# A change to a kernel

A Trainium2 kernel in raw Bass. Each change is traced through the code before it is run; then its result is given, and at the end why.

## The inputs

From the reference program:

~~~python
kernel_name = 'mk_flamingo_gated_d1_seqx_r4_a3a7af'
~~~

The reference program's inputs, by name, type and shape:

~~~text
x: float32 [16, 256, 256]
ctx_1024: float32 [16, 256, 256]
g_xattn: float32 [1]
g_ffn: float32 [1]
L0_xattn_wq: float32 [256, 256]
L0_xattn_wk: float32 [256, 256]
L0_xattn_wv: float32 [256, 256]
L0_ffn_Wg: float32 [8, 256]
L0_ffn_W1: float32 [8, 704, 256]
L0_ffn_W2: float32 [8, 704, 256]
L0_ffn_W3: float32 [8, 256, 704]
~~~

## The kernel

This version passes the check below. Parts that the changes do not touch are left out, as marked.

~~~python
from contextlib import ExitStack
import numpy as np
import concourse.bass as bass
from concourse import mybir
ALU = mybir.AluOpType
ACT = mybir.ActivationFunctionType
F32 = mybir.dt.float32
BF16 = mybir.dt.bfloat16
F16 = mybir.dt.float16
I32 = mybir.dt.int32
U32 = mybir.dt.uint32
AX_X = mybir.AxisListType.X
P = 128
EPS = 1e-5
TOP_K = 2
ONE = 1 << 23
XN_EXP = 11
def gated_cross_attention_and_experts(nc, x, ctxT, g_xattn, g_ffn, wqT, wkT, wv, WgT, W1T, W2T, W3T, out):
    B, S, D = x.shape
    E = WgT.shape[1]
    H = W3T.shape[0]
    T = B * S
    KD = D // P
    KT = S // P
    NT = T // P
    KF = H // P
    HL = H - KF * P
    KH = KF + 1
    KM = 2 * KF + 1
    HM = KF * P
    N2 = 2 * P
    HB = H // 2
    HEAD = 31
    ROW = D + 16
    W_AT, ID_AT = D, D + E
    RING = 10
    REGION = T + P
    MOE_TILES = (TOP_K * T + E * (P - 1)) // P
    BANK = 512
    ARENA = 6656
    COUNTED = 8
    COUNT_STEP = 13
    ROWS = 3
    PAIRS = 32
    SINGLES = MOE_TILES - 2 * PAIRS
    SLOTS = PAIRS + SINGLES
    EARLY = 8
    LATE_PAIRS = PAIRS - EARLY
    LATE = 2 * LATE_PAIRS + SINGLES
    AT_STEP = {2: 0, 3: 1, 5: 2, 6: 3, 8: 4, 9: 5, 11: 6, 12: 7, 14: 8, 15: 9}
    AT_PAIR = {0: 10, 1: 11, 2: 12, 3: 13, 4: 14, 5: 15}
    IN_STEPS = len(AT_STEP)
    STEP_OF = {m: n for n, m in AT_STEP.items()}
    assert S == KT * P and D == KD * P and KT == 2 and KD == 2 and E == 8 and HB <= BANK and B % 2 == 0
    assert HL == P // 2 and KM * P == 2 * H and RING % 2 == 0
    assert E * 2 == B
    assert EARLY * N2 <= TOP_K * S * COUNTED - E * (N2 - 1) and len(AT_PAIR) + 2 <= EARLY
    assert 2 * (LATE_PAIRS + SINGLES) >= LATE + E - 1 and PAIRS == 4 * EARLY and EARLY == 8
    PARTS = [(0, 0), (1, 0), (0, 1)]
    CONSTS = 2
    UNROLL = 8
# ... lines 62 to 68 left out
    xs = nc.dram_tensor("rows_by_expert", (E * REGION, ROW), F32, kind="Internal").ap()
    with ExitStack() as ctx:
        def sb(name, shape, dt=F32):
            return ctx.enter_context(nc.sbuf_tensor(name, shape, dt))
        def sem(name):
            return ctx.enter_context(nc.semaphore(name))
        psum = ctx.enter_context(nc.psum_tensor("psum", [P, 8, BANK], F32))
        bank = [psum[:, i, :] for i in range(8)]
        arena = ctx.enter_context(nc.sbuf_tensor("arena", [P, ARENA], F32))
        def carve(at, shape, rows=P):
            n = int(np.prod(shape))
            assert at + n <= ARENA
            names = " ".join("abcd"[:len(shape)])
            flat = arena[0:rows, at:at + n]
            if len(shape) == 1:
                return flat
            return flat.rearrange(f"p ({names}) -> p {names}", **dict(zip("abcd", shape)))
# ... lines 86 to 102 left out
        before = sb("before", [P, P], BF16)
# ... lines 104 to 108 left out
        iota_t = sb("iota_t", [1, LATE], I32)
        upto = sb("upto", [P, E, E])
        zrow = sb("zrow", [P, ROW])
        gates = sb("gates", [P, 2])
        tanh_g = sb("tanh_g", [P, 2])
        silu_first = sb("silu_first", [P, 2])
        xa = sb("xa", [P, RING * KT, D])
        xn2r = sb("xn2r", [P, ROWS, KT, ROW])
        xn2f = carve(0, [KT, D])
        ctx_s = carve(1024, [2, KD, S])
        stats = sb("stats", [P, 2, KT, 6])
        mv1 = sb("mv1", [P, 2, KT, 2])
        mv2 = sb("mv2", [P, 2, KT, 2])
        var_eps = sb("var_eps", [P, 2, 2 * KT])
        rstd = sb("rstd", [P, 2, 2 * KT])
        shift = sb("shift", [P, 2, KT])
        wq_mean = sb("wq_mean", [P, KD])
        x_t = carve(3072, [KD, S])
        z_s = carve(3584, [KD, S])
        v_s = carve(4096, [2, KT, D])
        nmax = sb("nmax", [P, KT])
        nbias = sb("nbias", [P, 2, KT])
        probs = carve(5120, [KT, S])
        sums = sb("sums", [P, 2, KT])
        rsum = sb("rsum", [P, KT])
        probs_t = carve(5632, [KT, S])
        x2_t = carve(6144, [KD, S])
        top8 = sb("top8", [P, KT, 8])
        idx8 = sb("idx8", [P, KT, 8], U32)
        hot = sb("hot", [P, KT, TOP_K, E])
        mask = sb("mask", [P, KT, E], BF16)
# ... lines 140 to 156 left out
        row_i = sb("row_i", [1, MOE_TILES], I32)
        def x_at(m):
            return KT * (m % RING)
        def spare_room(at, shape, dt=F32):
            n = int(np.prod(shape))
            assert at + n <= KH * D
            flat = w3_in[0:1].rearrange("p k d -> p (k d)")[:, at:at + n]
            if dt != F32:
                flat = flat.bitcast(dt)
            return flat if len(shape) == 1 else flat.rearrange("p (a b) -> p a b", b=shape[1])
# ... lines 167 to 186 left out
        hid_p = [carve(3072 + KH * N2, [2 * H]).bitcast(F16),
                 w12_in[:].rearrange("p a c h -> p (a c h)")[:, 4 * D:4 * D + 2 * H].bitcast(F16)]
        xg = xa[:].rearrange("p t d -> p (t d)")[:, x_at(6) * D:x_at(6) * D + 4 * ROW].rearrange("p (k h d) -> p k h d", k=2, h=2)
        meta = xg[:, :, :, D:ROW]
        wsum = sb("wsum", [P, 8])
# ... lines 192 to 202 left out
        s_w3 = sem("s_w3")
        s_sq = sem("s_sq")
        s_ssq = sem("s_ssq")
        s_half = sem("s_half")
        s_scale = sem("s_scale")
        s_hi12 = sem("s_hi12")
        s_hi3 = sem("s_hi3")
        s_lo12 = sem("s_lo12")
        s_lo3 = sem("s_lo3")
        s_wg_sum = sem("s_wg_sum")
        s_wg = sem("s_wg")
        s_pool = sem("s_pool")
        s_x2st = [sem(f"s_x2st{k}") for k in range(2)]
        s_xf = sem("s_xf")
        s_xh = sem("s_xh")
        s_shift = sem("s_shift")
        s_dummy = sem("s_dummy")
        s_x = [sem(f"s_x_{k}") for k in range(RING)]
        s_ctx = [sem(f"s_ctx{k}") for k in range(2)]
        s_st1 = sem("s_st1")
        s_st2 = sem("s_st2")
        s_mv1 = sem("s_mv1")
        s_mv2 = sem("s_mv2")
        s_ve = sem("s_ve")
        s_rstd = sem("s_rstd")
        s_xn2 = sem("s_xn2")
        s_t1 = sem("s_t1")
        s_t1_copied = sem("s_t1_copied")
        s_z = sem("s_z")
        s_z_copied = sem("s_z_copied")
        s_v = sem("s_v")
# ... lines 234 to 243 left out
        s_t2 = sem("s_t2")
        s_t2_copied = sem("s_t2_copied")
        s_rt = sem("s_rt")
        s_rcopy = sem("s_rcopy")
# ... lines 248 to 303 left out
        def pair(i):
            return not isinstance(i, int) or i < PAIRS
        def tiles(i, k4):
            if pair(i):
                return [(2 * i + h, i, 2 * k4 + h) for h in range(2)]
            return [(PAIRS + i, (PAIRS + i) // 2, (PAIRS + i) % 8)]
        def landed(i, j):
            if pair(i):
                return 32 * j + 32
            return 16 * PAIRS + 16 * ((i - PAIRS) // 2 + 1)
        def at_least(eng, s, v):
            if not (isinstance(v, int) and v <= 0):
                eng.wait_ge(s, v)
        def wait_alone(eng, s, v):
            if not isinstance(v, int):
                v = eng.to_reg(v)
                eng.wait_ge(s_const, CONSTS)
                eng.wait_ge(s, v)
            elif v > 0:
                eng.wait_ge(s, v)
        def live(m):
            return 0 <= m < B
        def half_of(m):
            return STEP_OF[m] % 2 if m < IN_STEPS else m % 2
        def rstd_made(m):
            return STEP_OF[m] + 2 if m < IN_STEPS else STEP_OF[IN_STEPS - 1] + 2 + m - IN_STEPS + 1
        def alone(m):
            return m >= IN_STEPS or STEP_OF[m] - 1 not in AT_STEP
        def take_experts(eng, held, expert, i, n):
            eng.load(held[UNROLL - n:], e_i[0:1, bass.ds(i, n)])
            for u in range(n):
                expert[u] = eng.snap(held[UNROLL - n + u], min_val=0, max_val=E - 1)
        def over_slots(eng, step, take=lambda i, n: None, planned=lambda: None):
            def written(a, b):
                for i in range(a, b):
                    step(i, i // 2, i % 4, i % UNROLL, lambda m: 0 <= m < SLOTS)
# ... lines 340 to 353 left out
        def _(sp):
            def load_x(m):
                if m >= RING:
                    sp.wait_ge(s_xn2, m - RING + 1)
                    sp.wait_ge(s_x2st[m % 2], 16 * ((m - RING) // 2 + 1))
                sp.dma_start(xa[:, x_at(m):x_at(m) + KT, :], x_v[m]).then_inc(s_x[m % RING], 16)
            def load_ctx(m):
                at_least(sp, s_v, m - 1)
                sp.dma_start(ctx_s[:, m % 2], ctx_v[m]).then_inc(s_ctx[m % 2], 16)
            def load_w12(m):
                at_least(sp, s_lo12, m - 1)
                if m % 2 == 0:
                    sp.dma_start(w12_in[:, 0], W1_v[:, :, m // 2, :]).then_inc(s_w12[0], 16)
                else:
                    sp.dma_start(w12_in[:, 1, :, 0:HL], W2_v[:, :, m // 2, HM:H]).then_inc(s_w12[1], 16)
                    sp.dma_start(w12_in[:, 1, :, HL:H], W2_v[:, :, m // 2, 0:HM]).then_inc(s_w12[1], 16)
            def load_w3(e):
                at_least(sp, s_lo3, e)
                sp.dma_start(w3_in[:, 0:KF, :], W3_v[:, :, e, :]).then_inc(s_w3, 16)
                for half in range(2):
                    sp.dma_start(w3_in[half * HL:(half + 1) * HL, KF, :], W3_w[:, e, :]).then_inc(s_w3, 16)
# ... lines 375 to 390 left out
            load_w3(0)
            load_w12(1)
            for m in range(B):
                if live(m + 4):
                    load_x(m + 4)
                if live(m + 2):
                    load_ctx(m + 2)
                    load_w12(m + 2)
                if m % 2 == 1 and live(m + 1):
                    load_w3((m + 1) // 2)
            sp.wait_ge(s_map, 1)
            for k in range(2):
                sp.wait_ge(s_scat[k], 16 * KT * TOP_K * ((COUNTED + 1 - k) // 2))
                sp.wait_ge(s_x2st[k], 16 * (5 - k))
            sp.wait_ge(s_xn2, 9)
            pad_at = [sp.alloc_register(f"pad_at_{e}") for e in range(E)]
            def pads():
                sp.wait_ge(s_pad_at, 1)
                sp.load(pad_at, pad_i[0:1, :])
                for e in range(E):
                    at = sp.snap(pad_at[e], min_val=e * REGION, max_val=e * REGION + T)
                    sp.dma_start(xs[bass.ds(at, P), :], zrow[:]).then_inc(s_pad, 16)
            def all_rows():
                for k in range(2):
                    sp.wait_ge(s_scat[k], 16 * KT * TOP_K * (B // 2))
                sp.wait_ge(s_pad, 16 * E)
                sp.wait_ge(s_map, 2)
            def moe_step(i, j, k4, u, on):
                k = k4 % 2
                if isinstance(i, int) and i == EARLY - 2:
                    pads()
                    all_rows()
                if on(i + 2):
                    wait_alone(sp, s_id, i + 1)
                    for h, (t, _, _) in enumerate(tiles(i + 2, (k4 + 2) % 4)):
                        at = sp.value_load(row_i[0:1, bass.ds(t, 1)], min_val=0, max_val=E * REGION - P)
                        sp.dma_start(xg[:, k, h, :], xs[bass.ds(at, P), :]).then_inc(s_row[k], 16)
# ... lines 428 to 431 left out
        def _(pool):
# ... lines 433 to 456 left out
            def deviations(n):
                k = n % 2
                a, b = (0 if n in AT_STEP else KT), (2 * KT if live(n + 1) else KT)
                if n in AT_STEP:
                    pool.wait_ge(s_mv2, AT_STEP[n] + 1)
                if live(n + 1):
                    pool.wait_ge(s_mv1, n + 2)
                    at_least(pool, s_exp, n)
                if n in AT_STEP:
                    at_least(pool, s_rcopy, AT_STEP[n] - (not alone(AT_STEP[n])))
                    ins = pool.tensor_scalar(var_eps[:, k, 0:KT], mv2[:, AT_STEP[n] % 2, :, 1], EPS, 2.0 ** (-2 * XN_EXP),
                                             ALU.add, ALU.mult)
                if live(n + 1):
                    ins = pool.tensor_scalar(var_eps[:, k, KT:2 * KT], mv1[:, 1 - k, :, 1], EPS, None, ALU.add)
                ins.then_inc(s_ve, 1)
                pool.wait_ge(s_ve, n + 2)
                pool.tensor_tensor(rstd[:, k, a:b], var_eps[:, k, a:b], neg_half[:, a:b], ALU.pow).then_inc(s_rstd, 1)
            def second_deviations(m):
                k = m % 2
                pool.wait_ge(s_mv2, m + 1)
                pool.wait_ge(s_rcopy, m - 1)
                pool.tensor_scalar(var_eps[:, k, 0:KT], mv2[:, k, :, 1], EPS, 2.0 ** (-2 * XN_EXP), ALU.add, ALU.mult).then_inc(s_ve, 1)
                pool.wait_ge(s_ve, rstd_made(m))
                pool.tensor_tensor(rstd[:, k, 0:KT], var_eps[:, k, 0:KT], neg_half[:, 0:KT], ALU.pow).then_inc(s_rstd, 1)
            def scatter(m):
                k = m % 2
                pool.wait_ge(s_slot, m + 1)
                pool.wait_ge(s_xn2, m + 1)
                for t in range(KT):
                    for c in range(TOP_K):
                        col = t * TOP_K + c
                        pool.indirect_dma_start(
                            out=xs[:, :], out_offset=bass.IndirectOffsetOnAxis(ap=slot_i[:, k, col:col + 1], axis=0),
                            in_=xn2r[:, m % ROWS, t, :], in_offset=None).then_inc(s_scat[k], 16)
            def low_rows(m):
                r = m % ROWS
                pool.wait_ge(s_xf, m + 1)
                pool.wait_ge(s_xh, m + 1)
                pool.tensor_copy(xn2r[:, r, :, ID_AT].bitcast(I32), token[:, KT * m:KT * m + KT])
                pool.tensor_tensor(xn2r[:, r, :, D // 2:D].bitcast(F16), xn2f,
                                   xn2r[:, r, :, 0:D // 2].bitcast(F16), ALU.subtract).then_inc(s_xn2, 1)
            for n in range(-1, B):
                deviations(n)
                if n - 2 in AT_STEP:
                    scatter(AT_STEP[n - 2])
                if n in AT_STEP:
                    low_rows(AT_STEP[n])
            scatter(IN_STEPS - 2)
            second_deviations(IN_STEPS)
            scatter(IN_STEPS - 1)
            low_rows(IN_STEPS)
            for k in range(2):
                pool.wait_ge(s_x2st[k], 16 * (B // 2))
            pool.wait_ge(s_dummy, 16)
            def add_rows(i, k4):
                for t, half, t8 in tiles(i, k4):
                    if t8 % 2 == 0:
                        if not (isinstance(t, int) and t == 0):
                            pool.wait_ge(s_add[1], 16 * half)
                    else:
                        pool.wait_ge(s_add[0], 16 * half + 16)
                    wait_alone(pool, s_y_copied, t + 1)
                    pool.indirect_dma_start(
                        out=out[:, :], out_offset=bass.IndirectOffsetOnAxis(ap=id_s[:, t8:t8 + 1], axis=0),
                        in_=y_s[:, t8 % 4, :], in_offset=None, compute_op=ALU.add).then_inc(s_add[t8 % 2], 16)
            for i in range(EARLY):
                if i + 1 in AT_PAIR:
                    second_deviations(AT_PAIR[i + 1])
                    low_rows(AT_PAIR[i + 1])
                if i in AT_PAIR:
                    scatter(AT_PAIR[i])
                add_rows(i, i % 4)
            with pool.Fori(EARLY // 4, PAIRS // 4) as q:
                for k4 in range(4):
                    add_rows(4 * q + k4, k4)
            for i in range(PAIRS, SLOTS):
                add_rows(i, i % 4)
        @block.scalar
        def _(act):
            act.wait_ge(s_qk, 1)
            act.activation(qk[:], z_ps, ACT.Copy).then_inc(s_qk_copied, 1)
            def gates_of_branches():
                act.wait_ge(s_gate, 32)
                act.activation(tanh_g[:], gates[:], ACT.Tanh).then_inc(s_tanh, 1)
                act.wait_ge(s_tanh, 1)
            def copy_probs(m):
                act.wait_ge(s_pt, m + 1)
                act.activation(probs_t, pt_ps, ACT.Copy).then_inc(s_pt_copied, 1)
            def norm_rows(m):
                act.wait_ge(s_shift, m + 1)
                at_least(act, s_xn2, m)
                for t in range(KT):
                    ins = act.activation(xn2f[:, t, :], xa[:, x_at(m) + t, :], ACT.Identity,
                                         scale=rstd[:, half_of(m), t:t + 1], bias=shift[:, m % 2, t:t + 1])
                ins.then_inc(s_xf, 1)
            def copy_rows(m, at=t2_ps):
                act.wait_ge(s_t2, m + 1)
                act.activation(x2_t, at, ACT.Copy).then_inc(s_t2_copied, 1)
            def store_rows(m):
                act.wait_ge(s_x2, m + 1)
                at_least(act, s_x2st[m % 2], 16 * (m // 2))
                act.dma_start(out_v[m], xa[:, x_at(m):x_at(m) + KT, :]).then_inc(s_x2st[m % 2], 16)
            def exponents(m):
                k = m % 2
                act.wait_ge(s_max, m + 1)
                for t in range(KT):
                    ins = act.activation(probs[:, t, :], sc_ps[:, t, :], ACT.Exp, bias=nbias[:, k, t:t + 1],
                                         scale=rstd[:, 1 - k, KT + t:KT + t + 1], accum_out=sums[:, k, t:t + 1])
                ins.then_inc(s_exp, 1)
            def squares(u):
                e = u // 2
                act.wait_ge(s_w12[u % 2], (1 + u % 2) * (16 * e + 16))
                at_least(act, s_ssq, u)
                ins = act.activation(w12[0][:, :, u * H:(u + 1) * H].bitcast(BF16), w12_in[:, u % 2], ACT.Square,
                                     accum_out=ssq[:, 0:1])
                if u % 2 == 1:
                    act.wait_ge(s_w3, 48 * e + 48)
                    ins = act.activation(w3[0][:, :, e * D:(e + 1) * D].bitcast(BF16), w3_in[:], ACT.Square,
                                         accum_out=ssq[:, 1:2])
                ins.then_inc(s_sq, 1)
            for n in range(-1, B):
                k, e = n % 2, n // 2
                if n == 0:
                    gates_of_branches()
                if live(n):
                    act.wait_ge(s_z, n + 1)
                    act.activation(z_s, z_ps, ACT.Copy).then_inc(s_z_copied, 1)
                    act.wait_ge(s_v, n + 1)
                    act.activation(v_s[:, k], v_ps, ACT.Copy, scale=tanh_g[:, 0:1]).then_inc(s_v_copied, 1)
                if n in AT_STEP:
                    copy_rows(AT_STEP[n])
                if live(n - 1):
                    copy_probs(n - 1)
                if n in AT_STEP:
                    norm_rows(AT_STEP[n])
                if live(n - 2):
                    store_rows(n - 2)
                if live(n):
                    act.wait_ge(s_scale, n + 1)
                    act.activation(w12[0][:, :, n * H:(n + 1) * H], w12_in[:, k], ACT.Copy,
                                   scale=w_scale[:, 0:1].bitcast(F32)).then_inc(s_hi12, 1)
                    exponents(n)
                if n == B - 1:
                    act.activation(silu_first[:], tanh_g[:], ACT.Silu)
                if live(n + 1):
                    act.wait_ge(s_t1, n + 2)
                    act.activation(x_t, t1_ps, ACT.Copy).then_inc(s_t1_copied, 1)
                if live(n) and k == 1:
                    act.activation(w3[0][:, :, e * D:(e + 1) * D], w3_in[:], ACT.Copy,
                                   scale=w_scale[:, 1:2].bitcast(F32)).then_inc(s_hi3, 1)
                if live(n + 1):
                    squares(n + 1)
            held = [act.alloc_register(f"expert_{u}") for u in range(UNROLL)]
            expert = {}
            def gate(i, u):
                act.wait_ge(s_g, i + 1)
                at_least(act, s_hmul, i)
                if pair(i):
                    act.activation(act_g[HL:P, KF * N2:KH * N2], gl_ps, ACT.Silu,
                                   scale=w_unscale[0:HL, 0, bass.ds(expert[u], 1)].bitcast(F32))
                    act.activation(act_g[:, 0:KF * N2], g_ps, ACT.Silu,
                                   scale=w_unscale[:, 0, bass.ds(expert[u], 1)].bitcast(F32)).then_inc(s_silu, 1)
                else:
                    act.activation(act_g[:, 0:H].rearrange("p (b h) -> p b h", b=2), g1_ps, ACT.Silu,
                                   scale=w_unscale[:, 0, bass.ds(expert[u], 1)].bitcast(F32)).then_inc(s_silu, 1)
            def copy_turned(i, k):
                n = N2 if pair(i) else P
                act.wait_ge(s_xt, i + 1)
                act.activation(xg_t[:, k, :, :, 0:n], xt_ps[:, :, :, 0:n], ACT.Copy).then_inc(s_xgt, 1)
            def high(i, k):
                if pair(i):
                    act.wait_ge(s_hmul, i + 1)
                    act.activation(hid_p[k][:, 0:KH * N2], hid, ACT.Copy).then_inc(s_hi, 1)
                else:
                    act.wait_ge(s_ht, i - PAIRS + 1)
                    act.activation(hid_p[k][:, 0:KH * P], ht_ps, ACT.Copy).then_inc(s_hi, 1)
            def copy_product(i, k4, h):
                t, half, t8 = tiles(i, k4)[h]
                act.wait_ge(s_y, t + 1)
                act.wait_ge(s_wsum, i + 1)
                if not (isinstance(t, int) and t < 4):
                    act.wait_ge(s_add[t8 % 2], 16 * (half - 1))
                act.activation(y_s[:, t8 % 4, :], y_ps[t8 % 2], ACT.Copy, scale=wsum[:, t8:t8 + 1]).then_inc(s_y_copied, 1)
            def moe_step(i, j, k4, u, on):
                k = k4 % 2
                at = i if isinstance(i, int) else None
                if at == 0:
                    copy_probs(B - 1)
                if on(i):
                    gate(i, u)
                if on(i - 2) and pair(i - 2):
                    copy_product(i - 2, (k4 - 2) % 4, 1)
                if at in AT_PAIR:
                    copy_rows(AT_PAIR[at], x10_ps)
                if on(i + 1):
                    copy_turned(i + 1, 1 - k)
                if on(i) and pair(i):
                    high(i, k)
                if at in AT_PAIR:
                    norm_rows(AT_PAIR[at])
                if at == 0:
                    store_rows(B - 2)
                    store_rows(B - 1)
                if on(i - 1):
                    copy_product(i - 1, (k4 - 1) % 4, 0)
                if on(i) and not pair(i):
                    high(i, k)
            act.wait_ge(s_unit, 1)
            act.wait_ge(s_map, 1)
            over_slots(act, moe_step, lambda i, n: take_experts(act, held, expert, i, n), lambda: act.wait_ge(s_map, 2))
        @block.tensor
        def _(pe):
            pe.wait_ge(s_wk, 16)
            pe.wait_ge(s_centred, 3)
            for i in range(KD):
# ... lines 672 to 676 left out
            def turn(dst, src, rows, cols, ident=ident):
                for c in range(cols):
                    for t in range(rows):
                        ins = pe.transpose(dst[:, c, t * P:(t + 1) * P], src[:, t, c * P:(c + 1) * P], ident[:])
                return ins
            def product(dst, left, right):
                for t in range(2):
                    for c in range(2):
                        ins = pe.matmul(dst[:, t, :], left[:, c, t * P:(t + 1) * P], right[:, c, :],
                                        start=(c == 0), stop=(c == 1))
                return ins
            def turn_probs(m):
                pe.wait_ge(s_exp, m + 1)
                at_least(pe, s_pt_copied, m)
                turn(pt_ps, probs, KT, KT).then_inc(s_pt, 1)
            def rank(m):
                pe.wait_ge(s_rcopy, m + 1)
                pe.wait_ge(s_seen1, m + 1)
                pe.matmul(rank_ps, before[:], mask[:].rearrange("p t e -> p (t e)"), start=True, stop=False)
                pe.matmul(rank_ps, ones[:], seen[:, m % 2].rearrange("p t e -> p (t e)"),
                          start=False, stop=True).then_inc(s_rank, 1)
            def values(m):
                pe.wait_ge(s_pt_copied, m + 1)
                pe.wait_ge(s_v_copied, m + 1)
                at_least(pe, s_x2, m)
                product(o_ps, probs_t, v_s[:, m % 2]).then_inc(s_pv, 1)
            def turn_rows(m, to=t2_ps):
                pe.wait_ge(s_x2, m + 1)
                at_least(pe, s_t2_copied, m)
                turn(to, xa[:, x_at(m):x_at(m) + KT, :], KT, KD).then_inc(s_t2, 1)
            def router(m):
                pe.wait_ge(s_t2_copied, m + 1)
                at_least(pe, s_rcopy, m)
                at_least(pe, s_place, m - (not alone(m)))
                if m < IN_STEPS:
                    pe.wait_ge(s_half, STEP_OF[m])
                pe.wait_ge(s_wg, 1)
                for t in range(KT):
                    for c in range(KD):
                        ins = pe.matmul(rt_ps[:, t * E:(t + 1) * E], x2_t[:, c, t * P:(t + 1) * P], wg_c[:, c, :],
                                        start=(c == 0), stop=(c == KD - 1))
                ins.then_inc(s_rt, 1)
            def count(m):
                pe.wait_ge(s_seen, m)
                pe.matmul(cnt_ps, ones[:], seen[:, m % 2, 0, :], start=True, stop=True).then_inc(s_cnt, 1)
            def weight_sum(u):
                pe.wait_ge(s_sq, u + 1)
                at_least(pe, s_half, u)
                w = 1 + u % 2
                pe.matmul(ssq_ps[:, 0:w], ones_f[:], ssq[:, 0:w], start=True, stop=True).then_inc(s_ssq, 1)
            for n in range(-1, B):
# ... lines 728 to 760 left out
                if live(n + 1):
                    m = n + 1
                    pe.wait_ge(s_x[m % RING], 16 * (m // RING) + 16)
                    at_least(pe, s_t1_copied, m)
                    turn(t1_ps, xa[:, x_at(m):x_at(m) + KT, :], KT, KD).then_inc(s_t1, 1)
            pe.wait_ge(s_lo12, 2 * E)
            pe.wait_ge(s_map, 1)
            def to_hidden(chunks, e, k):
                for j in chunks:
                    for q, w_part in enumerate((0, 1)):
                        for c in range(KD):
                            for x_part in range(2 - w_part):
                                ins = pe.matmul(flat_ps[:, j * N2:(j + 1) * N2], w12[w_part][:, c, bass.ds(e * (2 * H) + j * P, P)],
                                                xg_t[:, k, x_part, c, :], start=(q == 0 and c == 0 and x_part == 0),
                                                stop=(q == 1 and c == KD - 1))
                return ins
            def to_hidden_rows(dst, at, n, e, k):
                for q, (x_part, w_part) in enumerate(PARTS):
                    for c in range(KD):
                        ins = pe.matmul(dst, xg_t[:, k, x_part, c, 0:P], w12[w_part][:, c, bass.ds(e * (2 * H) + at, n)],
                                        start=(q == 0 and c == 0), stop=(q == len(PARTS) - 1 and c == KD - 1))
                return ins
            def turn_gathered(i, j, k):
                pe.wait_ge(s_row[k], landed(i, j))
                for half in range(2 if pair(i) else 1):
                    for h in range(2):
                        for c in range(KD):
                            at = h * (D // 2) + c * (P // 2)
                            ins = pe.transpose(xt_ps[:, h, c, half * P:(half + 1) * P],
                                               xg[:, k, half, at:at + P // 2].bitcast(F16), ident16[:])
                ins.then_inc(s_xt, 1)
            def turn_hidden(i):
                pe.wait_ge(s_hmul, i + 1)
                for c in range(KH):
                    at = P + c * P if c < KF else 0
                    ins = pe.transpose(ht_ps[:, c * P:(c + 1) * P], hid[:, at:at + P], ident[:])
                ins.then_inc(s_ht, 1)
            def to_output(i, k4, h, e):
                n = N2 if pair(i) else P
                t, _, t8 = tiles(i, k4)[h]
                pe.wait_ge(s_lo, i + 1)
                at_least(pe, s_y_copied, t)
                parts = [(c, 0, c) for c in range(KH)] + [(c, 1, c) for c in range(KH)] + [(KH + c, 0, c) for c in range(KF)]
                for q, (c, w_part, r) in enumerate(parts):
                    ins = pe.matmul(y_ps[t8 % 2], hid_p[k4 % 2][:, c * n + h * P:c * n + (h + 1) * P],
                                    w3[w_part][:, r, bass.ds(e * D, D)], start=(q == 0), stop=(q == len(parts) - 1))
                ins.then_inc(s_y, 1)
# ... lines 808 to 812 left out
            def take(i, n):
                for u in range(2):
                    pe.reg_mov(earlier[u], held[UNROLL - 2 + u])
                    expert[u - 2] = pe.snap(earlier[u], min_val=0, max_val=E - 1)
                take_experts(pe, held, expert, i, n)
            def moe_step(i, j, k4, u, on):
                k = k4 % 2
                at = i if isinstance(i, int) else None
                if on(i):
# ... lines 822 to 834 left out
                    else:
                        to_hidden_rows(g1_ps[:, 0, 0:HL], HM, HL, expert[u], k)
                        to_hidden_rows(g1_ps[:, 0, HL:HB], 0, HB - HL, expert[u], k)
                        to_hidden_rows(g1_ps[:, 1, :], HB - HL, HB, expert[u], k).then_inc(s_g, 1)
                    if at is not None and at - 1 in AT_PAIR:
                        rank(AT_PAIR[at - 1])
                        if AT_PAIR[at - 1] == B - 1:
                            count(B)
                if on(i - 2) and pair(i - 2):
                    to_output(i - 2, (k4 - 2) % 4, 1, expert[u - 2])
                if on(i):
                    at_least(pe, s_hmul, i)
                    if at == 0:
                        to_hidden(range(KH, KM - 1), expert[u], k)
                        pe.wait_ge(s_x2, B)
                        to_hidden(range(KM - 1, KM), expert[u], k).then_inc(s_u, 1)
                        rank(IN_STEPS - 1)
                    elif pair(i):
                        to_hidden(range(KH, KM), expert[u], k).then_inc(s_u, 1)
                    else:
                        for b in range(2):
                            ins = to_hidden_rows(u1_ps[:, b, :], H + b * HB, HB, expert[u], k)
                        ins.then_inc(s_u, 1)
                    if at in AT_PAIR:
                        pe.wait_ge(s_silu, i + 1)
                        turn_rows(AT_PAIR[at], x10_ps)
                if on(i + 1):
                    if at == -1:
# ... lines 863 to 865 left out
                if on(i - 1):
                    if at == 1:
                        pe.wait_ge(s_lo3, E)
                    to_output(i - 1, (k4 - 1) % 4, 0, expert[u - 1])
                if at in AT_PAIR:
                    router(AT_PAIR[at])
                if on(i) and not pair(i):
                    turn_hidden(i)
            over_slots(pe, moe_step, take, lambda: pe.wait_ge(s_map, 2))
        @block.vector
        def _(dve):
            dve.wait_ge(s_const, CONSTS)
            def scales(half_exp, ssq_at, scale_at, s_h, s_s, n):
                dve.tensor_scalar(half_exp, ssq_at.bitcast(I32), 24, None, ALU.logical_shift_right).then_inc(s_h, 1)
                dve.wait_ge(s_h, n + 1)
                dve.tensor_scalar(scale_at, half_exp, -float(ONE), 203.0 * ONE, ALU.mult, ALU.add).then_inc(s_s, 1)
            def unscale(dst, half_exp, less):
                return dve.tensor_scalar(dst, half_exp, float(ONE), float((51 - less) * ONE), ALU.mult, ALU.add)
            def centre_router():
                dve.wait_ge(s_wg_sum, 1)
                for c in range(KD):
                    ins = dve.scalar_tensor_tensor(out=wg_c[:, c, :], in0=wg_sum_ps, scalar=-1.0 / D, in1=wg_s[:, c, :],
                                                   op0=ALU.mult, op1=ALU.add)
                ins.then_inc(s_wg, 1)
            def lo12(u):
                e, k = u // 2, u % 2
                dve.wait_ge(s_hi12, u + 1)
                for c in range(KD):
                    ins = dve.scalar_tensor_tensor(out=w12[1][:, c, u * H:(u + 1) * H], in0=w12_in[:, k, c],
                                                   scalar=w_scale[:, 0:1].bitcast(F32), in1=w12[0][:, c, u * H:(u + 1) * H],
                                                   op0=ALU.mult, op1=ALU.subtract)
                ins.then_inc(s_lo12, 1)
            def lo3(e):
                dve.wait_ge(s_hi3, e + 1)
                dve.scalar_tensor_tensor(out=w3[1][:, :, e * D:(e + 1) * D], in0=w3_in[:], scalar=w_scale[:, 1:2].bitcast(F32),
                                         in1=w3[0][:, :, e * D:(e + 1) * D], op0=ALU.mult, op1=ALU.subtract).then_inc(s_lo3, 1)
            def centre():
                dve.wait_ge(s_wq, 16)
                dve.tensor_reduce(wq_mean[:], wq_t, AX_X, ALU.add).then_inc(s_centred, 1)
                dve.wait_ge(s_centred, 1)
                dve.tensor_scalar(wq_mean[:], wq_mean[:], 1.0 / D, None, ALU.mult).then_inc(s_centred, 1)
                dve.wait_ge(s_centred, 2)
                for c in range(KD):
                    ins = dve.tensor_scalar(wq_t[:, c, :], wq_t[:, c, :], wq_mean[:, c:c + 1], None, ALU.subtract)
                ins.then_inc(s_centred, 1)
            def first_moments(m):
                k = m % 2
                dve.wait_ge(s_x[m % RING], 16 * (m // RING) + 16)
                at_least(dve, s_mv1, m)
                for t in range(KT):
                    ins = dve.bn_stats(stats[:, 0, t, :], xa[:, x_at(m) + t, :])
                ins.then_inc(s_st1, 1)
                dve.wait_ge(s_st1, m + 1)
                at_least(dve, s_rstd, m - 1)
                for t in range(KT):
                    ins = dve.bn_aggr(mv1[:, k, t, :], stats[:, 0, t, :])
                ins.then_inc(s_mv1, 1)
            def high_rows(m):
                k = m % 2
                h = half_of(m)
                dve.wait_ge(s_rstd, rstd_made(m))
                dve.scalar_tensor_tensor(out=shift[:, k, :], in0=mv2[:, k, :, 0], scalar=-1.0, in1=rstd[:, h, 0:KT],
                                         op0=ALU.mult, op1=ALU.mult).then_inc(s_shift, 1)
                if m >= ROWS:
                    dve.wait_ge(s_scat[(m - ROWS) % 2], 16 * KT * TOP_K * ((m - ROWS) // 2 + 1))
                for t in range(KT):
                    ins = dve.tensor_scalar(xn2r[:, m % ROWS, t, 0:D // 2].bitcast(F16), xa[:, x_at(m) + t, :], mv2[:, k, t, 0:1],
                                            rstd[:, h, t:t + 1], ALU.subtract, ALU.mult)
                ins.then_inc(s_xh, 1)
            def slots(m):
                k = m % 2
                dve.wait_ge(s_rank, m + 1)
                dve.tensor_tensor(place[:], rank_ps.rearrange("p (t e) -> p t e", t=KT),
                                  region_of[:].unsqueeze(1).to_broadcast([P, KT, E]), ALU.add).then_inc(s_place, 1)
                dve.wait_ge(s_place, m + 1)
                dve.tensor_tensor(placed[:], hot[:], place[:].unsqueeze(2).to_broadcast([P, KT, TOP_K, E]),
                                  ALU.mult).then_inc(s_placed, 1)
                dve.wait_ge(s_placed, m + 1)
# ... lines 944 to 947 left out
            def maxima(m):
                dve.wait_ge(s_sc, m + 1)
                dve.tensor_reduce(nmax[:], sc_ps, AX_X, ALU.max, negate=True).then_inc(s_raw, 1)
                dve.wait_ge(s_raw, m + 1)
                dve.wait_ge(s_rstd, m + 1)
                dve.tensor_tensor(nbias[:, m % 2, :], nmax[:], rstd[:, 1 - m % 2, KT:2 * KT], ALU.mult).then_inc(s_max, 1)
            def residual(m):
                dve.wait_ge(s_exp, m + 1)
                dve.reciprocal(rsum[:], sums[:, m % 2, :]).then_inc(s_rsum, 1)
                dve.wait_ge(s_rsum, m + 1)
                dve.wait_ge(s_pv, m + 1)
                for t in range(KT):
                    x2 = xa[:, x_at(m) + t, :]
                    ins = dve.scalar_tensor_tensor(out=x2, in0=o_ps[:, t, :], scalar=rsum[:, t:t + 1], in1=x2,
                                                   op0=ALU.mult, op1=ALU.add)
                ins.then_inc(s_x2, 1)
            def second_moments(m):
                dve.wait_ge(s_x2, m + 1)
                at_least(dve, s_mv2, m)
                for t in range(KT):
                    ins = dve.bn_stats(stats[:, 1, t, :], xa[:, x_at(m) + t, :])
                ins.then_inc(s_st2, 1)
                dve.wait_ge(s_st2, m + 1)
                for t in range(KT):
                    ins = dve.bn_aggr(mv2[:, m % 2, t, :], stats[:, 1, t, :])
                ins.then_inc(s_mv2, 1)
            def choose(m):
# ... lines 975 to 992 left out
                dve.tensor_tensor(seen[:, k, 1, :], seen[:, k, 0, :], mask[:, 0, :], ALU.add).then_inc(s_seen1, 1)
                dve.wait_ge(s_rstd, rstd_made(m))
                for t in range(KT):
                    ins = dve.scalar_tensor_tensor(out=xn2r[:, m % ROWS, t, W_AT:W_AT + E], in0=rt_ps[:, t * E:(t + 1) * E],
                                                   scalar=rstd[:, half_of(m), t:t + 1], in1=mask[:, t, :], op0=ALU.mult, op1=ALU.mult)
                ins.then_inc(s_rcopy, 1)
                dve.wait_ge(s_seen1, m + 1)
                dve.tensor_tensor(seen[:, 1 - k, 0, :], seen[:, k, 1, :], mask[:, 1, :], ALU.add).then_inc(s_seen, 1)
            def units():
                dve.wait_ge(s_half, B)
                dve.wait_ge(s_tanh, 1)
                unscale(w_unscale[:, 0:2, :], halves[:, 0:2, :], XN_EXP)
                unscale(w_unscale[:, 2, :], halves[:, 2, :], XN_EXP)
                dve.tensor_scalar(h_unit[:, 0, :], halves[:, 0, :], -float(ONE), float((203 - HEAD) * ONE), ALU.mult, ALU.add)
                link(dve.tensor_scalar(h_unit[:, 1, :], halves[:, 0, :], float(ONE), float((51 + HEAD) * ONE), ALU.mult, ALU.add))
                link(dve.tensor_tensor(unscale_y[:], w_unscale[:, 1, :].bitcast(F32), w_unscale[:, 2, :].bitcast(F32), ALU.mult))
                dve.scalar_tensor_tensor(out=unscale_y[:], in0=unscale_y[:], scalar=tanh_g[:, 1:2], in1=h_unit[:, 1, :].bitcast(F32),
                                         op0=ALU.mult, op1=ALU.mult).then_inc(s_unit, 1)
            plan = [0]
            def link(ins):
                plan[0] += 1
                ins.then_inc(s_plan, 1)
                dve.wait_ge(s_plan, plan[0])
            def full_pairs():
# ... lines 1017 to 1032 left out
                dve.tensor_scalar(early_rows[:, :, 1], early_row, float(P), None, ALU.add).then_inc(s_map, 1)
                link(dve.tensor_tensor(done[:], ends[:, 0:E], ntile[:], ALU.subtract))
                dve.tensor_scalar(done[:], done[:], float(EARLY), None, ALU.min)
                link(dve.tensor_scalar(ends[:, 0:E], ends[:, 0:E], float(EARLY), None, ALU.min))
                link(dve.tensor_tensor(done[:], ends[:, 0:E], done[:], ALU.subtract))
            def pads():
                dve.tensor_tensor(pad_f[:], cnt_ps[0:1], region_of[0:1, :], ALU.add)
                link(dve.tensor_scalar(cnt_i[:], cnt_ps[0:1], float(P - 1), None, ALU.add))
                dve.tensor_copy(pad_i[:], pad_f[:]).then_inc(s_pad_at, 1)
                link(dve.tensor_scalar(ntile[:], cnt_i[:], P.bit_length() - 1, None, ALU.logical_shift_right))
                dve.tensor_scalar(late_half, iota_t[:], 1, None, ALU.logical_shift_right)
                link(dve.scalar_tensor_tensor(out=left[:], in0=done[:], scalar=-2.0, in1=ntile[:], op0=ALU.mult, op1=ALU.add))
                dve.tensor_scalar(late_slot, late_half, float(LATE_PAIRS), None, ALU.min)
                dve.scalar_tensor_tensor(out=late_odd, in0=late_half[:, 0:2 * LATE_PAIRS], scalar=-2.0, in1=iota_t[:, 0:2 * LATE_PAIRS],
                                         op0=ALU.mult, op1=ALU.add)
                link(dve.tensor_scalar(half_of_left[:], left[:], 1, None, ALU.logical_shift_right))
                link(dve.tensor_scalar(length[:, 0:E], half_of_left[:], 2.0, None, ALU.mult))
                link(dve.tensor_tensor(length[:, E:2 * E], left[:], length[:, 0:E], ALU.subtract))
            def other_slots():
                dve.scalar_tensor_tensor(out=begin[:, 0:E], in0=done[:], scalar=float(N2), in1=region_of[0:1, :], op0=ALU.mult, op1=ALU.add)
# ... lines 1053 to 1058 left out
                link(dve.tensor_reduce(ends[:], late_upto, AX_X, ALU.add))
                dve.tensor_tensor(gap[:, 0:2 * E - 1], begin[:, 1:2 * E], begin[:, 0:2 * E - 1], ALU.subtract)
                dve.tensor_scalar(real_pairs[:], ends[:, E - 1:E], 0.5, None, ALU.mult)
                link(dve.tensor_scalar(ends[:, E:2 * E], ends[:, E:2 * E], ends[:, E - 1:E], None, ALU.add))
                link(dve.scalar_tensor_tensor(out=gap[:, 0:2 * E - 1], in0=length[:, 0:2 * E - 1], scalar=-float(P), in1=gap[:, 0:2 * E - 1],
                                              op0=ALU.mult, op1=ALU.add))
                dve.tensor_scalar(late_over, late_slot, real_pairs[:, 0:1], 0.0, ALU.subtract, ALU.max)
                link(dve.scalar_tensor_tensor(out=late_odd, in0=late_slot[:, 0:2 * LATE_PAIRS], scalar=real_pairs[:, 0:1], in1=late_odd,
                                              op0=ALU.is_ge, op1=ALU.mult))
                link(dve.tensor_tensor(late_at, iota_t[:], late_over, ALU.subtract))
                link(dve.scalar_tensor_tensor(out=late_at[:, 0:2 * LATE_PAIRS], in0=late_odd, scalar=float(2 * LATE),
                                              in1=late_at[:, 0:2 * LATE_PAIRS], op0=ALU.mult, op1=ALU.add))
# ... lines 1071 to 1075 left out
                link(dve.tensor_reduce(late_row, late_past, AX_X, ALU.add))
                dve.tensor_tensor(late_e, late_e, late_over, ALU.subtract)
                link(dve.scalar_tensor_tensor(out=late_row, in0=late_at, scalar=float(P), in1=late_row, op0=ALU.mult, op1=ALU.add))
                dve.tensor_scalar(e_i[:, EARLY:PAIRS], late_e[:, 0:2 * LATE_PAIRS].rearrange("p (n h) -> p n h", h=2)[:, :, 0],
# ... lines 1080 to 1122 left out
            def weights_and_rows(i, j, k4, e):
                ts = tiles(i, k4)
                k, n, at = k4 % 2, len(ts), ts[0][2]
                dve.wait_ge(s_row[k], landed(i, j))
                if not (isinstance(i, int) and i < 4):
                    dve.wait_ge(s_y_copied, ts[-1][0] - 7)
                dve.tensor_scalar(wsum[:, at:at + n].unsqueeze(2), meta[:, k, 0:n, bass.ds(e, 1)], unscale_y[:, bass.ds(e, 1)], None,
                                  ALU.mult).then_inc(s_wsum, 1)
                if not (isinstance(i, int) and i < 4):
                    for t, half, t8 in ts:
                        dve.wait_ge(s_add[t8 % 2], 16 * (half - 3))
                dve.tensor_copy(id_s[:, at:at + n].unsqueeze(2), meta[:, k, 0:n, E:E + 1].bitcast(I32)).then_inc(s_id, 1)
            def mixed(i, e):
                dve.wait_ge(s_silu, i + 1)
                at_least(dve, s_lo, i)
                dve.scalar_tensor_tensor(out=hid[HL:P, KF * N2:KH * N2], in0=ul_ps, scalar=h_unit[HL:P, 0, bass.ds(e, 1)].bitcast(F32),
                                         in1=act_g[HL:P, KF * N2:KH * N2], op0=ALU.mult, op1=ALU.mult).then_inc(s_h5, 1)
# ... lines 1140 to 1153 left out
            def low(i, k):
                n = N2 if pair(i) else P
                full = hid if pair(i) else ht_ps
                dve.wait_ge(s_hi, i + 1)
                dve.tensor_tensor(hid_p[k][0:HL, KF * n:KH * n], full[HL:P, KF * n:KH * n], hid_p[k][HL:P, KF * n:KH * n], ALU.subtract)
                dve.tensor_tensor(hid_p[k][:, KH * n:KM * n], full[:, 0:KF * n], hid_p[k][:, 0:KF * n], ALU.subtract).then_inc(s_lo, 1)
            def moe_step(i, j, k4, u, on):
                k = k4 % 2
# ... lines 1162 to 1189 left out
def kernel(x, ctx_1024, g_xattn, g_ffn, L0_xattn_wq, L0_xattn_wk, L0_xattn_wv, L0_ffn_Wg, L0_ffn_W1, L0_ffn_W2, L0_ffn_W3):
# ... lines 1191 to 1208 left out
    for name, a in laid.items():
        a = np.ascontiguousarray(a)
        arrays[f"in_{name}"] = a
        args.append(nc.dram_tensor(f"in_{name}", a.shape, mybir.dt.from_np(a.dtype), kind="ExternalInput").ap())
    args.append(nc.dram_tensor("out_0", (x.shape[0] * x.shape[1] + P, x.shape[2]), F32, kind="ExternalOutput").ap())
# ... lines 1214 to 1217 left out
~~~

## The check

Each version is built for the chip and then run in the instruction-level simulator with its race detector on. The run must end, and the outputs must be finite and agree with the reference within bounds. A version can fail by a data race, a semaphore race, a deadlock, NaN or inf, wrong values, a read of memory that it has not written, or a refusal by the build. The simulator fills memory that was never written with NaN and refuses most reads of bytes that still belong to an earlier tile.

## Change 1, to the kernel above

~~~diff
--- before.py
+++ after.py
@@ -121,7 +121,6 @@
         mv2 = sb("mv2", [P, 2, KT, 2])
         var_eps = sb("var_eps", [P, 2, 2 * KT])
         rstd = sb("rstd", [P, 2, 2 * KT])
-        shift = sb("shift", [P, 2, KT])
         wq_mean = sb("wq_mean", [P, KD])
         x_t = carve(3072, [KD, S])
         z_s = carve(3584, [KD, S])
@@ -215,7 +214,6 @@
         s_x2st = [sem(f"s_x2st{k}") for k in range(2)]
         s_xf = sem("s_xf")
         s_xh = sem("s_xh")
-        s_shift = sem("s_shift")
         s_dummy = sem("s_dummy")
         s_x = [sem(f"s_x_{k}") for k in range(RING)]
         s_ctx = [sem(f"s_ctx{k}") for k in range(2)]
@@ -488,6 +486,13 @@
                         pool.indirect_dma_start(
                             out=xs[:, :], out_offset=bass.IndirectOffsetOnAxis(ap=slot_i[:, k, col:col + 1], axis=0),
                             in_=xn2r[:, m % ROWS, t, :], in_offset=None).then_inc(s_scat[k], 16)
+            def norm_rows(m):
+                pool.wait_ge(s_rstd, rstd_made(m))
+                at_least(pool, s_xn2, m)
+                for t in range(KT):
+                    ins = pool.tensor_scalar(xn2f[:, t, :], xa[:, x_at(m) + t, :], mv2[:, m % 2, t, 0:1],
+                                             rstd[:, half_of(m), t:t + 1], ALU.subtract, ALU.mult)
+                ins.then_inc(s_xf, 1)
             def low_rows(m):
                 r = m % ROWS
                 pool.wait_ge(s_xf, m + 1)
@@ -497,12 +502,15 @@
                                    xn2r[:, r, :, 0:D // 2].bitcast(F16), ALU.subtract).then_inc(s_xn2, 1)
             for n in range(-1, B):
                 deviations(n)
+                if n in AT_STEP:
+                    norm_rows(AT_STEP[n])
                 if n - 2 in AT_STEP:
                     scatter(AT_STEP[n - 2])
                 if n in AT_STEP:
                     low_rows(AT_STEP[n])
             scatter(IN_STEPS - 2)
             second_deviations(IN_STEPS)
+            norm_rows(IN_STEPS)
             scatter(IN_STEPS - 1)
             low_rows(IN_STEPS)
             for k in range(2):
@@ -522,6 +530,7 @@
             for i in range(EARLY):
                 if i + 1 in AT_PAIR:
                     second_deviations(AT_PAIR[i + 1])
+                    norm_rows(AT_PAIR[i + 1])
                     low_rows(AT_PAIR[i + 1])
                 if i in AT_PAIR:
                     scatter(AT_PAIR[i])
@@ -542,13 +551,6 @@
             def copy_probs(m):
                 act.wait_ge(s_pt, m + 1)
                 act.activation(probs_t, pt_ps, ACT.Copy).then_inc(s_pt_copied, 1)
-            def norm_rows(m):
-                act.wait_ge(s_shift, m + 1)
-                at_least(act, s_xn2, m)
-                for t in range(KT):
-                    ins = act.activation(xn2f[:, t, :], xa[:, x_at(m) + t, :], ACT.Identity,
-                                         scale=rstd[:, half_of(m), t:t + 1], bias=shift[:, m % 2, t:t + 1])
-                ins.then_inc(s_xf, 1)
             def copy_rows(m, at=t2_ps):
                 act.wait_ge(s_t2, m + 1)
                 act.activation(x2_t, at, ACT.Copy).then_inc(s_t2_copied, 1)
@@ -587,8 +589,6 @@
                     copy_rows(AT_STEP[n])
                 if live(n - 1):
                     copy_probs(n - 1)
-                if n in AT_STEP:
-                    norm_rows(AT_STEP[n])
                 if live(n - 2):
                     store_rows(n - 2)
                 if live(n):
@@ -652,8 +652,6 @@
                     copy_turned(i + 1, 1 - k)
                 if on(i) and pair(i):
                     high(i, k)
-                if at in AT_PAIR:
-                    norm_rows(AT_PAIR[at])
                 if at == 0:
                     store_rows(B - 2)
                     store_rows(B - 1)
@@ -924,8 +922,6 @@
                 k = m % 2
                 h = half_of(m)
                 dve.wait_ge(s_rstd, rstd_made(m))
-                dve.scalar_tensor_tensor(out=shift[:, k, :], in0=mv2[:, k, :, 0], scalar=-1.0, in1=rstd[:, h, 0:KT],
-                                         op0=ALU.mult, op1=ALU.mult).then_inc(s_shift, 1)
                 if m >= ROWS:
                     dve.wait_ge(s_scat[(m - ROWS) % 2], 16 * KT * TOP_K * ((m - ROWS) // 2 + 1))
                 for t in range(KT):
~~~

### Trace

1. Hunks, in order.
- Buffer `shift` and semaphore `s_shift` are deleted.
- Pool gains `norm_rows(m)`. It waits on `s_rstd` and `s_xn2`, reads `xa`, `mv2` and `rstd`, writes `xn2f`, and increments `s_xf`.
- Pool calls it after `deviations(n)` in the loop, after `second_deviations(IN_STEPS)`, and after `second_deviations(AT_PAIR[i + 1])`.
- ACT loses `norm_rows` and both its calls, with the waits on `s_shift` and `s_xn2`.
- DVE `high_rows` loses the `shift` instruction and its increment.

2. Deleted names. The printed users of `shift` and `s_shift` were the ACT function and the `high_rows` instruction, and both go. Parts of `choose`, `slots`, `full_pairs`, `other_slots`, `moe_step` and the DVE step loop are left out, so nothing more is claimed there. `s_xf` still has exactly one incrementing engine, now Pool.

3. Can the new wait `pool.wait_ge(s_rstd, rstd_made(m))` be met? `deviations(-1)` brings `s_rstd` to 1, and `deviations(n)` brings it to n+2.
- First trip: m=0 at n=2, `rstd_made(0)` = 4, reached by `deviations(2)` just before.
- Middle: m=4 at n=8, value 10, reached by `deviations(8)`.
- m=9 at n=15: value 17. For n=15 `live(16)` is false but 15 is in `AT_STEP`, so the increment exists.
- m=10: 15+2+1 = 18, from `second_deviations(10)`.
- Last: m=15 gives 23, from the sixth call, issued at i=4.

Each wait looks back on Pool's own queue, so none blocks for ever.

4. Does `at_least(pool, s_xn2, m)` hang? It needs `low_rows(m-1)`, which precedes on Pool in every case: `low_rows(0)` at n=2, `norm_rows(1)` at n=3; `low_rows(9)` at n=15, `norm_rows(10)` after it; `low_rows(14)` at i=3, `norm_rows(15)` at i=4. The same wait orders the overwrite of `xn2f` after its previous reader. `low_rows` then waits `s_xf >= m+1`, given by the `norm_rows(m)` call before it; `s_xh` comes from DVE `high_rows`, which depends on `s_rstd` and on a scatter three rows older. For m=3 that is `scatter(0)`, issued at n=4, before n=6. There is no cycle.

5. Same-engine visibility on Pool. The Trainium skill's GPSIMD page warns that consecutive Pool instructions are no barrier between the Q7 cores. `rstd` is written by the `ALU.pow` instruction with `.then_inc(s_rstd, 1)` and waited on before `norm_rows`. `xn2f` is incremented on `s_xf` by the last of the two `tensor_scalar` and waited on in `low_rows`. The first `tensor_scalar` writes another half of `xn2f`; every core works through its share in queue order, so completion of the second on all cores covers the first.

6. Is `xa` finished when Pool reads it? `residual(m)` writes it with `s_x2`; `second_moments(m)` waits `s_x2 >= m+1` and increments `s_mv2`; Pool has waited `s_mv2 >= m+1` in `deviations` or `second_deviations`. Is it overwritten too early? `load_x(m)` waits `s_xn2 >= m-RING+1`, and that increment follows `low_rows`, which waited for `s_xf`. `xg` begins at `x_at(6)*D` = 3072 and takes 4*272 = 1088 elements, to 4160, so it covers rows of m=6, 7 and 8; SP waits `s_xn2 >= 9`. These stay closed.

7. Is `rstd` overwritten under the new reader? The writers are Pool instructions issued after `low_rows(m)` has waited for `s_xf`, and the index matches: `half_of(m)` is `STEP_OF[m] % 2`, the `k` of `deviations`, for m < `IN_STEPS`, and `m % 2`, the `k` of `second_deviations`, for the later ones. DVE readers of columns `0:KT` remain behind the `s_rcopy` waits. Removing the ACT reader takes away a constraint only.

8. `mv2` gains a longer-lived reader. DVE `second_moments(m+2)` rewrites `mv2[:, m % 2]`, and prints no wait on `s_xf` or `s_xn2`. Can it overtake `norm_rows(m)`? Formerly Pool's read of `mv2` ended before `s_rstd` for m. Now it ends later. But `norm_rows(m)` completes before `low_rows(m)`, and the next Pool `rstd` is issued after that. So any DVE wait for `rstd_made(m+1)` closes it. For m=0: `high_rows(1)` waits 5, from `deviations(3)`, after `low_rows(0)` at n=2; `second_moments(2)` serves n=5. For m=8: `high_rows(9)` waits 17, past `low_rows(8)` at n=14. For m=10: `high_rows(11)` waits 19, from the call at i=0, after `low_rows(10)`. It is safe where `high_rows(m+1)` precedes `second_moments(m+2)` on DVE. The calling order is in the left-out lines; were `second_moments(m+2)` to come first, a data race would result. The printed lines do not show that.

9. ACT side. After the removal, `copy_probs` is followed by `store_rows`, which has its own `s_x2` wait. `exponents` waits `s_max`, `copy_rows` waits `s_t2`, `copy_product` waits `s_y`, `s_wsum` and `s_add`. No remaining ACT access took its order from `s_shift` or `s_xn2`: `copy_turned` goes through `s_xt`, thence `s_row`, thence SP's own waits. `hid_p[0]` is written by `high` after `s_hmul`, and that stood before the removed call.

10. DVE neighbours. `high_rows` now goes from the `s_rstd` wait straight to the scatter wait and its subtract-multiply. Its `mv2` input is ordered through `s_mv2`, Pool and `s_rstd`, so no stale read follows.

11. Operands. All are SBUF, which GPSIMD may access. `mv2[:, m % 2, t, 0:1]` and `rstd[..., t:t + 1]` are [P, 1] and both F32. The input and output are [P, D]. The Trainium skill does not say that Pool refuses two pointer scalars in `tensor_scalar`; Pool already runs `tensor_scalar` with two operations, and DVE uses the same pointer form.

12. Values. The old result was x*rstd - mean*rstd; the new one is (x - mean)*rstd, the same formula `high_rows` uses for the F16 part. `low_rows` subtracts that part, so the residue matches at least as well, with the 2^11 scale kept by `rstd`. `bn_aggr` index 0 is the mean, as `high_rows` uses it.

13. Forecast: a pass. The riskiest new access is Pool's read of `mv2[:, m % 2, t, 0:1]` against `second_moments(m+2)`, closed by `dve.wait_ge(s_rstd, rstd_made(m))` in `high_rows(m+1)` provided it comes first. The remaining doubt is that unseen DVE order, which would give a data race.

Verdict before the run: it passes the check (chance of passing: 72 in 100).

### Result

The version failed with a data race.

~~~text
RaceCondition: Single-core race (core 0)
WRITE(xa) without proper synchronization with prior op READ(xa) which is PE instruction #442, but this WRITE is only synchronized with PE instructions through #433. The current op is SDMA packets on HWDGE queue of SP (qSPDynamicHW) engines 0,1,2,3,4,5,6,7,8,9,10,11,12,13,14,15 (#90 on engine 0).
Prior Instruction I-3751 :  PE Matmult wait:S[s_t2_copied]>=8 out=[dt.float32@psum_set+3072:[[4096, 128], [1, 128]]] in=[dt.float32@ident_set:[[128, 128], [1, 128]], dt.float32@xa_set+4096:[[5120, 128], [1, 128]]] start_tensor_calc=True stop_tensor_calc=True is_transpose=True tile_size=(128, 128) tile_position=(0, 0) 
Current Instruction I-248 :  SP DMACopy out=[dt.float32@xa_set+3888:[[5120, 128], [1, 272]], R64[SP_bcreg0_lo:SP_bcreg0_hi]] in=[dt.float32@rows_by_expert_set:R[SP_tmp_246][[272, 128], [1, 272]], R64[SP_bcreg0_lo:SP_bcreg0_hi]] queue=qSPDynamicHW mode=Copy oob_is_err=True cce_op=AluOpType.bypass single_packet=False ant_dge_precooked=True  update:S[s_row1]+=16
~~~

## Trying a fix

The message pairs SP's DMA into `xa` at 3888, 272 elements long, with PE transpose #442, which reads `xa` at 4096; PE is covered only through #433. `xg` starts at 12*256 = 3072 and one row is 272, so 3888 is `xg[:, 1, 1, :]` and ends at 4160, inside row m=8. The transpose waits `s_t2_copied` >= 8, which is `turn_rows(8)`. Formerly `s_xn2` >= 9 implied ACT's `norm_rows(8)`, queued behind `copy_rows(8)` and its `s_t2` >= 9. Moving `norm_rows` to Pool removed that link; trace step 6 counted only `s_xn2`. The repair must order SP after `turn_rows(8)`, so SP itself waits `s_t2` >= 9, just before the region is reused. Rows 6 and 7 and every `load_x` of m >= 10 stay covered: the preceding `load_w12` waits `s_lo12`, hence `s_hi12`, at an ACT step later than the row's `copy_rows`.

~~~diff
--- before.py
+++ after.py
@@ -402,4 +402,5 @@
                 sp.wait_ge(s_x2st[k], 16 * (5 - k))
             sp.wait_ge(s_xn2, 9)
+            sp.wait_ge(s_t2, 9)
             pad_at = [sp.alloc_register(f"pad_at_{e}") for e in range(E)]
             def pads():
~~~

Nine increments of `s_t2` cover `turn_rows(0)` to `turn_rows(8)`, so all transposes of row 8 end before SP writes `xg`. The tenth increment follows on the same PE queue and is harmless. The old chain already implied this wait, so a deadlock is unlikely. The remaining risk is a second lost ordering: left-out buffers over row 9 of `xa`, or `mv2` rewritten by `second_moments` before Pool reads it. A pass is more likely than not. Chance of passing: 77 in 100.

The patched version passed the check.

The run confirms that the added `s_t2` wait closes the reported race and shows no second fault in this check; the patched version was not run on a chip. It cures the fault with a real order and keeps the whole change. What it gives up is small: slot 0, which does not touch row set 8, also stays behind this wait. The try's doubts about left-out buffers and about `mv2` did not show. The PE calls of `turn_rows` and the DVE calls of `lo12` for the loop are in left-out lines, so the try's count of nine and its cover for the other rows rest on those calls coming in order of their argument; the run agrees with that. The printed lines show no other place to mend.

## Why change 1 failed

The rule is the message's: a write must be synchronized with the prior read. Before the change, ACT's queue order protected these lines, because the count SP waited for passed through an engine that had already waited for the transposes. A chip can be harmed: the Trainium skill's overview page calls unsynced concurrent access to the same memory a real hazard, and the DMA could replace the data before PE reads it (not run).

The trace in hindsight. Step 6 failed. It computed the overlap correctly, "to 4160, so it covers rows of m=6, 7 and 8; SP waits `s_xn2 >= 9`", and then closed it. It asked only whether Pool's read was finished. PE also reads those rows in `turn(to, xa[:, x_at(m):x_at(m) + KT, :], KT, KD)`, and no step listed that reader. Step 6 closed `load_x` with the same omission, which did no harm there because of the `s_lo12` waits.

Step 9 asked which ACT accesses lost an order. It did not ask which waits elsewhere had relied on ACT's queue. Following `s_xn2` 9 backwards through the new code gives `low_rows(8)`, Pool's `norm_rows(8)`, `s_rstd` and `s_mv2`, and never `copy_rows(8)`; the `s_rcopy` 8 of `deviations(14)` reaches back only to earlier row sets. The loss of the ACT link was visible in the printed lines. The order on DVE, which raises `s_xh`, is left out, and the message shows that it does not supply this order. Step 7's claim that removing the ACT reader "takes away a constraint only" holds for `rstd`; the moved read also carried this order.

Step 8's doubt about `mv2` was conditional. The patched version keeps that access and passed. Step 13 therefore named the wrong access as the riskiest, and its forecast of a pass was wrong.

To carry over. When a block that raises a semaphore moves to another engine, list what the old engine had already waited for at that point, and for each wait on that semaphore or on one raised after it check every access to the bytes that the wait guards, by any engine or DMA, reads and writes alike, not only the moved one. An access is safe if any chain of waits still covers it, where queue order links a wait to the later instructions of the engine that passed it, and an engine's compute to the increment of a later compute instruction of that engine.
